# A change to a kernel

A Trainium2 kernel in Tile for eight cores. Each change is traced through the code before it is run; then its result is given, and at the end why.

## The inputs

From the reference program:

~~~python
kernel_name = 'mk_prb_d2_jaxref_r8_bf2dc6'
~~~

The reference program's inputs, by name, type and shape, before any split over the cores:

~~~text
L0_attn_x: bfloat16 [8, 512, 128]
L0_attn_W_in: bfloat16 [384, 128]
L0_attn_conv_w: bfloat16 [192, 1, 4]
L0_attn_conv_b: bfloat16 [192]
L0_attn_W_g: bfloat16 [384, 192]
L0_attn_b_g: bfloat16 [384]
L0_attn_forget_base: bfloat16 [192]
L0_attn_W_out: bfloat16 [128, 192]
L0_ffn_router_w: bfloat16 [128, 16]
L0_ffn_router_b: bfloat16 [16]
L0_ffn_w1: bfloat16 [16, 128, 256]
L0_ffn_b1: bfloat16 [16, 256]
L0_ffn_w2: bfloat16 [16, 256, 128]
L0_ffn_b2: bfloat16 [16, 128]
L1_attn_Wk: bfloat16 [128, 16]
L1_attn_Wv: bfloat16 [128, 16]
L1_attn_Wq: bfloat16 [8, 128, 16]
L1_attn_Wp: bfloat16 [128, 128]
L1_attn_bp: bfloat16 [128]
L1_ffn_Wg: bfloat16 [8, 128]
L1_ffn_W1: bfloat16 [8, 256, 128]
L1_ffn_b1: bfloat16 [8, 256]
L1_ffn_A1: bfloat16 [8, 16, 128]
L1_ffn_B1: bfloat16 [8, 256, 16]
L1_ffn_W2: bfloat16 [8, 128, 256]
L1_ffn_b2: bfloat16 [8, 128]
L1_ffn_A2: bfloat16 [8, 16, 256]
L1_ffn_B2: bfloat16 [8, 128, 16]
L1_ffn_W3: bfloat16 [8, 256, 128]
L1_ffn_b3: bfloat16 [8, 256]
L1_ffn_A3: bfloat16 [8, 16, 128]
L1_ffn_B3: bfloat16 [8, 256, 16]
~~~

## The kernel

This version passes the check below.

~~~python
import concourse.tile as tile
import concourse.bass as bass
from concourse import mybir
from concourse.masks import make_identity
from concourse.replica_groups import PhysicalAddress, get_dma_mask_from_physical, logical_to_physical_core_id
F32 = mybir.dt.float32
BF = mybir.dt.bfloat16
AF = mybir.ActivationFunctionType
ALU = mybir.AluOpType
AX = mybir.AxisListType
ALL8 = ("core_a", "core_b", "hbm")
def input_shard_spec():
    spec = {"L0_attn_x": (ALL8, None, None)}
    for n in ("W1", "A1", "B1", "W2", "A2", "B2", "W3", "A3", "B3"):
        spec["L1_ffn_" + n] = (ALL8, None, None)
    for n in ("b1", "b3"):
        spec["L1_ffn_" + n] = (ALL8, None)
    return spec
def kernel(tc, ins, outs):
    nc = tc.nc
    out = outs[0]
    with tc.tile_pool(name="const", bufs=1) as cp, \
         tc.tile_pool(name="work", bufs=2) as wp, \
         tc.tile_pool(name="ps", bufs=1, space=bass.MemoryType.PSUM) as pp:
        with tc.manual_schedule():
            body(tc, nc, ins, out, cp, wp, pp)
def body(tc, nc, ins, out, cp, wp, pp):
    PE, V, S, G, SY = nc.tensor, nc.vector, nc.scalar, nc.gpsimd, nc.sync
    def mm(o, l, r, start=False, stop=True):
        return PE.matmul(o, l, r, start=start, stop=stop, skip_group_check=True)
    cdram = nc.dram_tensor("c_scratch", [16, 512], BF)
    gdram = nc.dram_tensor("g_scratch", [8, 512], BF)
    def T(shape, dt, name, tag=None):
        return cp.tile(shape, dt, name=name, tag=tag or name)
    def mmps(shape=(128, 512), dt=F32, name="mm"):
        return pp.tile(list(shape), dt, name=name, tag="mm", bufs=3)
    def scps(name="sc"):
        return pp.tile([128, 2, 512], F32, name=name, tag="sc", bufs=2)
    I0 = lambda n: ins["L0_attn_" + n]
    F0 = lambda n: ins["L0_ffn_" + n]
    L = lambda n: ins["L1_ffn_" + n]
    flat = lambda a: a.rearrange("p a b -> p (a b)")
    tokn = lambda a: a.rearrange("p (q n) -> p n q", n=4)
    x_tok = T([128, 4, 128], BF, "x_tok")
    win_n = T([96, 4, 128], BF, "win_n")
    vcol = T([96, 2, 2], BF, "vcol")
    cw = T([96, 2, 4], BF, "cw")
    wg_n = T([96, 4, 192], BF, "wg_n")
    rw0 = T([128, 16], BF, "rw0")
    rb0 = T([128, 16], BF, "rb0")
    w1s = T([128, 16, 256], BF, "w1s")
    wbc = T([128, 16, 256], BF, "wbc")
    w2s = T([128, 16, 2, 128], BF, "w2s")
    wgT = T([97, 2, 384], BF, "wgT")
    wo_n = T([128, 192], BF, "wo_n")
    b2p = T([128, 128], BF, "b2p")
    ident = T([128, 128], BF, "ident")
    a13 = T([16, 2, 128], BF, "a13")
    bc13 = T([128, 2, 2], BF, "bc13")
    w1n = T([128, 2, 128], BF, "w1n")
    w3n = T([128, 2, 128], BF, "w3n")
    w2n = T([128, 256], BF, "w2n")
    a2 = T([16, 256], BF, "a2")
    b1n = T([128, 2, 16], BF, "b1n")
    b3n = T([128, 2, 16], BF, "b3n")
    b2n = T([128, 16], BF, "b2n")
    b2q = T([128, 128], BF, "b2q")
    wgn = T([8, 128], BF, "wgn")
    wqn = T([128, 8, 16], BF, "wqn")
    wkn = T([128, 16], BF, "wkn")
    wvn = T([128, 16], BF, "wvn")
    wpn = T([128, 128], BF, "wpn")
    SY.dma_start(out=x_tok[:], in_=I0("x")[0].rearrange("(p n) d -> p n d", n=4))
    S.dma_start(out=vcol[:, 0, :], in_=I0("forget_base").rearrange("(j p) -> p j", p=96))
    SY.dma_start(out=win_n[:], in_=I0("W_in").rearrange("(j p) d -> p j d", p=96))
    S.dma_start(out=cw[:], in_=I0("conv_w").rearrange("(j p) o k -> p j (o k)", p=96))
    SY.dma_start(out=rw0[:], in_=F0("router_w")[:, :])
    def ld_w1(e0, e1):
        SY.dma_start(out=w1s[1:128, e0:e1, :], in_=F0("w1")[e0:e1, 1:128].rearrange("e h i -> h e i"))
        SY.dma_start(out=wbc[1:128, e0:e1, :],
                     in_=F0("w1")[e0:e1, 0].rearrange("(o e) i -> o e i", o=1).to_broadcast([127, e1 - e0, 256]))
    def ld_w2(e0, e1):
        SY.dma_start(out=w2s[:, e0:e1], in_=F0("w2")[e0:e1].rearrange("e (p k) h -> p e k h", k=2))
    SY.dma_start(out=wg_n[:], in_=I0("W_g").rearrange("(j p) k -> p j k", p=96))
    SY.dma_start(out=w1s[0:1, :, :], in_=F0("b1").rearrange("(o e) i -> o e i", o=1))
    ld_w1(0, 2)
    SY.dma_start(out=rb0[:], in_=F0("router_b").rearrange("(o e) -> o e", o=1).to_broadcast([128, 16]))
    SY.dma_start(out=vcol[:, 1, :], in_=I0("conv_b").rearrange("(j p) -> p j", p=96))
    ld_w1(2, 6)
    SY.dma_start(out=wgT[96:97, 1, :], in_=I0("b_g").rearrange("(o c) -> o c", o=1))
    ld_w1(6, 11)
    SY.dma_start(out=wo_n[:], in_=I0("W_out")[:, :])
    ld_w1(11, 16)
    ld_w2(0, 5)
    ld_w2(5, 10)
    SY.dma_start(out=w2n[:], in_=L("W2")[0])
    SY.dma_start(out=a2[:], in_=L("A2")[0])
    SY.dma_start(out=b2n[:], in_=L("B2")[0])
    S.preload_act_table_set("natural_log_exp_and_others")
    make_identity(nc, ident[:])
    onep = T([128, 1], F32, "onep")
    rowsel = T([128, 2], F32, "rowsel")
    xnT = T([128, 516], BF, "xnT")
    xb0 = T([96, 512], BF, "xb0")
    xb1 = T([97, 512], BF, "xb1")
    w2f = T([128, 512], BF, "w2f")
    cT0 = T([128, 512], BF, "cT0")
    kone = T([128, 1], F32, "kone")
    jm = T([128, 4], F32, "jm")
    va = T([128, 4, 17], BF, "va")
    eps5 = T([128, 1], F32, "eps5")
    V.memset(eps5[:], 1e-5)
    V.memset(onep[:], 1.0 + 1e-6)
    V.memset(rowsel[:, 0:1], 1.0)
    V.memset(rowsel[:, 1:2], 0.0)
    V.memset(rowsel[0:1, 0:1], 0.0)
    V.memset(rowsel[0:1, 1:2], 1.0)
    V.memset(xnT[:, 0:4], 0.0)
    V.memset(flat(wbc[0:1, 0:6, :]).bitcast(F32), 0.0)
    V.memset(w2f[:].bitcast(F32), 0.0)
    V.tensor_reduce(jm[:], ident[:].rearrange("p (j r) -> p j r", r=32), axis=AX.X, op=ALU.add)
    V.tensor_reduce(kone[:], ident[:].rearrange("p (j r) -> p r j", r=32)[:, 16, :], axis=AX.X, op=ALU.add)
    V.memset(va[:], 1.0)
    jmb = T([128, 4], BF, "jmb")
    V.tensor_copy(jmb[:], jm[:])
    G.memset(cT0[:].bitcast(F32), 0.0)
    G.memset(xb1[96:97, :], 1.0)
    G.memset(b2p[:], 0.0)
    G.memset(b2q[:], 0.0)
    G.memset(flat(wbc[0:1, 6:16, :]).bitcast(F32), 0.0)
    def fill(n, w=512):
        t = mmps(name="fill")
        for i in range(n):
            mm(t[:, 0:w], ident[:], w2f[:, 0:w], start=True)
    warm = mmps(name="warm")
    for i in range(16):
        mm(warm[:, 0:128], ident[:], ident[:], start=True)
    class Router:
        def __init__(s, lg, E, topk, nm):
            s.lg, s.E, s.topk, s.nm = lg, E, topk, nm
            s.m8 = T([128, 4, 8], F32, "m8" + nm)
            s.ex = T([128, 4, E], F32, "ex" + nm)
            s.t2 = T([128, 4, E], F32, "t2" + nm)
            s.mk = T([128, 4, E], F32, "mk" + nm)
            s.dn = T([128, 4], F32, "dn" + nm)
            s.cb = T([128, 4, E], BF, "cbt" + nm)
        def bce(s, a):
            return a.to_broadcast([128, 4, s.E])
        def a0(s):
            for n in range(4):
                V.max(s.m8[:, n, :], s.lg[:, n, :])
            V.tensor_tensor(s.ex[:], s.lg[:], s.bce(s.m8[:, :, 0:1]), ALU.subtract)
        def a1(s):
            S.activation(s.ex[:], s.ex[:], AF.Tanh, scale=0.5)
            V.tensor_tensor(s.mk[:], s.lg[:], s.bce(s.m8[:, :, s.topk - 1:s.topk]), ALU.is_ge)
        def a1e(s):
            S.activation(s.ex[:], s.ex[:], AF.Exp)
            V.tensor_tensor(s.mk[:], s.lg[:], s.bce(s.m8[:, :, s.topk - 1:s.topk]), ALU.is_ge)
        def b(s):
            V.tensor_scalar(s.t2[:], s.ex[:], -1.0, 1.0, ALU.mult, ALU.add)
            V.reciprocal(s.t2[:], s.t2[:])
        def c0(s):
            V.scalar_tensor_tensor(s.ex[:], s.ex[:], 1.0, s.t2[:], ALU.add, ALU.mult)
            s.c0e()
        def c0e(s):
            V.tensor_tensor(s.ex[:], s.ex[:], s.mk[:], ALU.mult)
            V.tensor_reduce(s.dn[:], s.ex[:], axis=AX.X, op=ALU.add)
            V.reciprocal(s.dn[:], s.dn[:])
            V.tensor_tensor(s.cb[:], s.ex[:], s.bce(s.dn[:].rearrange("p (n o) -> p n o", o=1)), ALU.mult)
        def bcast(s, scratch, bc, e0, e1):
            src = scratch[e0:e1, :].rearrange("(o e) t -> o e t", o=1).to_broadcast([128, e1 - e0, 512])
            SY.dma_start(out=bc[:, e0:e1, :], in_=src)
    accY = pp.tile([128, 4, 128], F32, name="accY", tag="acc", bufs=1)
    xpT = T([128, 512], BF, "xpT")
    xr = xnT[:, 4:516]
    xrn = tokn(xr)
    diag = T([96, 2, 4, 96], BF, "diag")
    wgate = T([128, 2, 96], BF, "wgate")
    wconv = T([128, 2, 4, 96], BF, "wconv")
    sp = T([96, 4], F32, "sp")
    cal = T([96, 2], F32, "cal")
    cb96 = T([96, 2], F32, "cb96")
    lg0 = T([128, 4, 16], F32, "lg0")
    cb0 = T([128, 16, 512], BF, "cb0")
    r0 = Router(lg0, 16, 4, "r0")
    xbs = [xb0, xb1]
    hms = [wp.tile([128, 2, 512], BF, name="hm", tag="hm", bufs=16) for e in range(16)]
    hss = {}
    tfi = [T([96, 2, 512], F32, f"tfi{j}") for j in range(2)]
    us = [T([96, 512], BF, f"u{j}") for j in range(2)]
    tcs = [T([96, 512], F32, f"tc{j}") for j in range(2)]
    als = [T([96, 512], F32, f"al{j}") for j in range(2)]
    a2s = [T([96, 512], F32, f"a2t{j}") for j in range(2)]
    bes = [T([96, 512], BF, f"be{j}") for j in range(2)]
    hs_ = [T([96, 512], BF, f"h{j}") for j in range(2)]
    gt = T([96, 2, 512], BF, "gt")
    woT = T([96, 2, 128], BF, "woT")
    mine = T([128, 768], BF, "mine")
    wall = T([128, 8, 768], BF, "wall")
    bT = T([16, 640], BF, "bT")
    w13c = T([128, 2, 2, 128], BF, "w13c")
    a13c = T([16, 2, 128], BF, "a13c")
    wq4 = T([128, 2, 4, 32], BF, "wq4")
    wk4 = T([128, 4, 32], BF, "wk4")
    cmask = T([128, 128], BF, "cmask")
    cwide = T([128, 512], BF, "cwide")
    Mp = T([128, 4, 2, 128], BF, "Mp")
    gT = T([128, 512], BF, "gT")
    wgT1 = T([128, 8], BF, "wgT1")
    every = T([128, 2, 8, 256], BF, "every")
    x2T = T([128, 512], BF, "x2T")
    x2p = T([128, 512], BF, "x2p")
    ps = {}
    class Norm:
        def __init__(s, src, dst, dstp, nm):
            s.src, s.dst, s.dstp, s.nm = src, tokn(dst), tokn(dstp), nm
            s.st = [T([128, 2, 6], F32, f"st{nm}{h}") for h in range(2)]
            s.mv = [T([128, 2, 2], F32, f"mv{nm}{h}") for h in range(2)]
            s.rs = [T([128, 2], F32, f"rs{nm}{h}") for h in range(2)]
            s.xn = [T([128, 2, 128], BF, f"xn{nm}{h}") for h in range(2)]
            s.pt = {}
        def stats(s, h):
            for n in range(2):
                V.bn_stats(s.st[h][:, n, :], s.src[:, 2 * h + n, :])
            for n in range(2):
                V.bn_aggr(s.mv[h][:, n, :], s.st[h][:, n, :])
        def rstd(s, h):
            S.activation(s.rs[h][:], s.mv[h][:, :, 1], AF.Ln, bias=eps5[:, 0:1])
            S.activation(s.rs[h][:], s.rs[h][:], AF.Exp, scale=-0.5)
        def apply(s, h):
            for n in range(2):
                V.tensor_scalar(s.xn[h][:, n, :], s.src[:, 2 * h + n, :], s.mv[h][:, n, 0:1], s.rs[h][:, n:n + 1],
                                ALU.subtract, ALU.mult)
        def turn(s, h):
            s.pt[h] = mmps(shape=(128, 256), dt=BF, name="pt" + s.nm)
            for n in range(2):
                PE.transpose(s.pt[h][:, n * 128:(n + 1) * 128], s.xn[h][:, n, :], ident[:])
        def out(s, h, act):
            evac(S if act else V, s.dst[:, 2 * h:2 * h + 2, :], s.pt[h][:].rearrange("p (n q) -> p n q", n=2))
        def outp(s, h):
            V.tensor_scalar(s.dstp[:, 2 * h:2 * h + 2, :], s.pt[h][:].rearrange("p (n q) -> p n q", n=2),
                            rowsel[:, 0:1], rowsel[:, 1:2], ALU.mult, ALU.add)
    n0 = Norm(x_tok, xr, xpT[:], "0")
    n1 = Norm(accY, x2T[:], x2p[:], "1")
    def evac(eng, o, i):
        if eng is S:
            S.activation(o, i, AF.Copy)
        else:
            V.tensor_copy(o, i)
    def F(n):
        for i in range(n):
            mm(accY[:, 0, :], ident[:], w2f[:, 0:128])
    def SP_():
        S.activation(sp[:, 0:2], vcol[:, 0, :], AF.Abs)
        S.activation(sp[:, 0:2], sp[:, 0:2], AF.Exp, scale=-1.0)
        S.activation(sp[:, 0:2], sp[:, 0:2], AF.Ln, bias=1.0)
    def cal_():
        V.tensor_scalar(sp[:, 2:4], vcol[:, 0, :], 0.0, None, ALU.max)
        V.tensor_tensor(sp[:, 0:2], sp[:, 0:2], sp[:, 2:4], ALU.add)
        V.tensor_scalar(cal[:], sp[:, 0:2], -4.0, None, ALU.mult)
        V.tensor_copy(cb96[:], vcol[:, 1, :])
    def table(name):
        return lambda: S.preload_act_table_set(name)
    def res():
        mm(flat(accY[:]), ident[:], flat(x_tok[:]), start=True)
    def diag_(j):
        V.tensor_tensor(diag[:, j],
                        ident[0:96, 0:96].rearrange("p (o c) -> p o c", o=1).to_broadcast([96, 4, 96]),
                        cw[:, j].rearrange("p (k o) -> p k o", o=1).to_broadcast([96, 4, 96]), ALU.mult)
    def pd():
        for i, n in enumerate(("1", "3")):
            G.dma_start(out=(w1n, w3n)[i][:], in_=L("W" + n)[0].rearrange("(p k) d -> p k d", k=2))
            G.dma_start(out=(b1n, b3n)[i][:], in_=L("B" + n)[0].rearrange("(p k) r -> p k r", k=2))
            G.dma_start(out=bc13[:, i, :], in_=L("b" + n)[0].rearrange("(p k) -> p k", k=2))
            G.dma_start(out=a13[:, i, :], in_=L("A" + n)[0])
    def pg():
        p = ps["g"] = mmps(name="pg")
        for j in range(2):
            mm(p[:, j * 96:(j + 1) * 96], win_n[:, j, :], ident[0:96, 0:96], start=(j == 0))
    def wga():
        V.tensor_copy(flat(wgate[:]), ps["g"][:, 0:192])
    def pc():
        p = ps["c"] = scps(name="pc")
        for j in range(2):
            mm(p[:, j, 0:384], win_n[:, 2 + j, :], flat(diag[:, j]), start=True)
    def wcv():
        evac(S, wconv[:].rearrange("p j k c -> p j (k c)"), ps["c"][:, :, 0:384])
    def plg0():
        p = ps["lg"] = mmps(name="plg")
        for n in range(4):
            mm(p[:, n * 16:(n + 1) * 16], xrn[:, n, :], rw0[:], start=(n == 0))
    def lg():
        V.tensor_tensor(lg0[:], ps["lg"][:, 0:64].rearrange("p (n e) -> p n e", n=4),
                        rb0[:].rearrange("p (o e) -> p o e", o=1).to_broadcast([128, 4, 16]), ALU.add)
    def rT0():
        p = ps["rT"] = mmps(dt=BF, name="pcT0")
        for n in range(4):
            PE.transpose(p[0:16, n * 128:(n + 1) * 128], r0.cb[:, n, :], ident[:])
    def cTc():
        V.tensor_copy(tokn(cT0[0:16, :]), ps["rT"][0:16, :].rearrange("p (n q) -> p n q", n=4))
        SY.dma_start(out=cdram[:, :], in_=cT0[0:16, :])
        SY.dma_start(out=b2p[0:16, :], in_=F0("b2")[:, :])
        SY.dma_start(out=wqn[:], in_=ins["L1_attn_Wq"].rearrange("q c d -> c q d"))
        SY.dma_start(out=wkn[:], in_=ins["L1_attn_Wk"][:, :])
        SY.dma_start(out=wgn[:], in_=L("Wg")[:, :])
        r0.bcast(cdram, cb0, 0, 2)
        r0.bcast(cdram, cb0, 2, 6)
        ld_w2(10, 16)
        r0.bcast(cdram, cb0, 6, 11)
        r0.bcast(cdram, cb0, 11, 16)
        SY.dma_start(out=wvn[:], in_=ins["L1_attn_Wv"][:, :])
        SY.dma_start(out=wpn[:], in_=ins["L1_attn_Wp"][:, :])
        SY.dma_start(out=b2q[0:8, :], in_=L("b2")[:, :])
        SY.dma_start(out=b2q[8:9, :], in_=ins["L1_attn_bp"].rearrange("(o c) -> o c", o=1))
    def px(j):
        p = ps["x", j] = mmps(name="px")
        for k in range(4):
            mm(p[0:96, :], wconv[:, j, k, :], xnT[:, 1 + k:1 + k + 512], start=(k == 0))
    def xb(j):
        if j in (0, 1):
            V.tensor_scalar(xbs[j][0:96, :], ps["x", j][0:96, :], cb96[:, j:j + 1], None, ALU.add)
        else:
            S.activation(xbs[j][0:96, :], ps["x", j][0:96, :], AF.Identity, bias=cb96[:, j:j + 1])
    def pw(kb):
        p = ps["w", kb] = mmps(name="pw")
        for g in range(4):
            mm(p[0:96, g * 96:(g + 1) * 96], wg_n[:, g, kb * 96:(kb + 1) * 96], ident[0:96, 0:96], start=(g == 0))
    def wg(kb):
        evac(V if kb in (1,) else S, wgT[0:96, kb, :], ps["w", kb][0:96, 0:384])
    def ga(j):
        p = ps["f", j] = scps(name="pfi")
        for i in range(2):
            mm(p[0:96, i, :], wgT[0:96, 0, i * 192 + j * 96:i * 192 + (j + 1) * 96], xb0[:], start=True)
            mm(p[0:96, i, :], wgT[0:97, 1, i * 192 + j * 96:i * 192 + (j + 1) * 96], xb1[:])
    def TF(j):
        S.activation(tfi[j][:], ps["f", j][0:96], AF.Tanh, scale=0.5)
    def u(j):
        V.scalar_tensor_tensor(us[j][:], tfi[j][:, 1, :], 1.0, xbs[j][0:96, :], ALU.add, ALU.mult)
    def tc_(j):
        G.tensor_scalar(tcs[j][:], tfi[j][:, 0, :], 1.0, cal[:, j:j + 1], ALU.add, ALU.mult)
    def pgt():
        p = ps["gt"] = scps(name="pgt")
        for j in range(2):
            mm(p[0:96, j, :], wgate[:, j, :], xr, start=True)
    def GT():
        S.activation(gt[:], ps["gt"][0:96], AF.Gelu)
    def w1(e):
        (V if e in (0, 1) else G).tensor_tensor(w1s[:, e, :], w1s[:, e, :], wbc[:, e, :], ALU.subtract)
    def H(e):
        p = ps["h", e] = scps(name="ph")
        for k in range(2):
            mm(p[:, k, :], w1s[:, e, k::2], xpT[:], start=True)
    def GE(e):
        S.activation(hms[e][:], ps["h", e][:], AF.Gelu)
    def s_(e, k):
        (G if (e, k) in ((2, 1), (3, 1), (5, 1), (6, 1), (8, 1), (9, 1), (10, 1), (12, 1), (13, 1)) else V).tensor_tensor(hms[e][:, k, :], hms[e][:, k, :], cb0[:, e, :], ALU.mult)
    def acc(h, src, w):
        for n in (2 * h, 2 * h + 1):
            mm(accY[:, n, :], src[:, n, :], w)
    def o_(e, k, h):
        acc(h, tokn(hms[e][:, k, :]), w2s[:, e, k, :])
    def AL(j):
        S.activation(als[j][:], tcs[j][:], AF.Exp)
    def A2(j):
        V.tensor_tensor(a2s[j][:], als[j][:], als[j][:], ALU.mult)
    def LN(j):
        S.activation(a2s[j][:], a2s[j][:], AF.Ln, bias=onep[0:96, 0:1], scale=-1.0)
    def BE(j):
        S.activation(bes[j][:], a2s[j][:], AF.Exp, scale=0.5)
    def SU(j):
        V.tensor_tensor(us[j][:], us[j][:], bes[j][:], ALU.mult)
    def SC(j):
        V.tensor_tensor_scan(hs_[j][:], als[j][:], us[j][:], 0.0, ALU.mult, ALU.add)
    def SG(j):
        V.tensor_tensor(hs_[j][:], hs_[j][:], gt[:, j, :], ALU.mult)
    def SO(j, h):
        acc(h, tokn(hs_[j][:]), woT[:, j, :])
    def b2(h):
        acc(h, tokn(cT0[:]), b2p[:])
    def pb():
        p = ps["b"] = mmps(name="pbt")
        for i, bn in enumerate((b1n, b3n)):
            for k in range(2):
                mm(p[0:16, i * 256 + k * 128:i * 256 + (k + 1) * 128], bn[:, k, :], ident[:], start=(i == 0 and k == 0))
    def bt():
        evac(V, bT[:, 0:512], ps["b"][0:16, :])
    def pb2():
        p = ps["b2"] = mmps(name="pbt2")
        mm(p[0:16, 0:128], b2n[:], ident[:], start=True)
    def bt2():
        V.tensor_copy(bT[:, 512:640], ps["b2"][0:16, 0:128])
    def po():
        p = ps["po"] = mmps(name="po")
        for kb in range(2):
            mm(p[0:96, kb * 128:(kb + 1) * 128], wo_n[:, kb * 96:(kb + 1) * 96], ident[:], start=(kb == 0))
    def wo():
        V.tensor_scalar(flat(woT[:]), ps["po"][0:96, 0:256], 0.5, None, ALU.mult)
    def wc():
        for i, wn in enumerate((w1n, w3n)):
            V.tensor_tensor(w13c[:, i], wn[:], wn[:, :, 0:1].to_broadcast([128, 2, 128]), ALU.subtract)
            V.tensor_copy(w13c[:, i, :, 0], bc13[:, i, :])
    def ac():
        V.tensor_tensor(a13c[:], a13[:], a13[:, :, 0:1].to_broadcast([16, 2, 128]), ALU.subtract)
    def p13():
        p = ps["13"] = mmps(name="pw13")
        for i in range(2):
            for k in range(2):
                mm(p[:, i * 256 + k * 128:i * 256 + (k + 1) * 128], w13c[:, i, k, :], ident[:],
                   start=(i == 0 and k == 0))
            mm(p[:, i * 256:(i + 1) * 256], a13c[:, i, :], bT[:, i * 256:(i + 1) * 256])
    def mi():
        V.tensor_copy(mine[:, 0:512], ps["13"][:])
    def p2():
        p = ps["2"] = mmps(name="pw2")
        for k in range(2):
            o = p[:, k * 128:(k + 1) * 128]
            mm(o, w2n[:, k::2], ident[:], start=(k == 0))
            mm(o, a2[:, k::2], bT[:, 512:640])
    def mi2():
        V.tensor_copy(mine[:, 512:768], ps["2"][:, 0:256])
    def c1():
        G.memset(wq4[:], 0.0)
        G.memset(wk4[:], 0.0)
        G.memset(cmask[:], 0.0)
        G.affine_select(out=cmask[:], in_=cmask[:], compare_op=ALU.is_ge, fill=-30000.0, base=0,
                        pattern=[[-1, 128]], channel_multiplier=1)
        G.memset(cwide[:], 0.0)
        G.affine_select(out=cwide[:, 384:512], in_=cwide[:, 384:512], compare_op=ALU.is_ge, fill=-30000.0, base=0,
                        pattern=[[-1, 128]], channel_multiplier=1)
        G.memset(Mp[:].rearrange("p a b c -> p (a b c)").bitcast(F32), 0.0)
        G.memset(gT[:].bitcast(F32), 0.0)
        G.memset(gT[0:9, :], 1.0)
    def c2():
        G.tensor_copy(wq4[:, :, :, 0:16], wqn[:].rearrange("c (g j) d -> c g j d", g=2))
        G.tensor_copy(wk4[:, :, 0:16], wkn[:].rearrange("c (o d) -> c o d", o=1).to_broadcast([128, 4, 16]))
    def zero():
        G.memset(every[:].rearrange("p a b c -> p (a b c)").bitcast(F32), 0.0)
    def pz():
        p = ps["z"] = mmps(name="pz")
        mm(p[:, 0:8], wgn[:], ident[0:8, 0:8], start=True)
    def wt():
        V.tensor_copy(wgT1[:], ps["z"][:, 0:8])
    order = """
        BN_1 res zero SP BN_0 F_3 pg RS_1 diag_0 RS_0 diag_1 pd TG AP_1 F_11 pc AP_0 TP_1 wga pw_0 w1_0 wcv TP_0
        xp_1 xp_0 CP_1 cal CP_0 F_7 H_0 w1_1 wg_0 plg pgt GE_0 lg ra px_0 w1_3 GT H_1 w1_4 xb_0 rt H_3 w1_2 GE_1
        rb px_1 w1_6 GE_3 rc w1_8 H_6 c1 po H_8 GE_6 wo rT xb_1 GE_8 H_2 cTc pw_1 GE_2 H_4 wg_1 w1_13 GE_4 F_3
        ga_0 w1_14 ac wc w1_9 ga_1 TF_0 w1_7 w1_5 pb2 pb TF_1 u_0 H_7 tc_0 bt pz b2_1 b2_0 GE_7 c2 H_5 wt s_1_1
        w1_10 s_1_0 GE_5 o_1_1_0 o_1_1_1 s_0_1 tc_1 H_13 u_1 o_0_1_0 w1_12 o_1_0_1 TLN H_9 s_2_0 s_4_1 s_5_1
        o_2_0_0 o_2_0_1 s_4_0 o_0_1_1 o_4_1_0 s_3_0 o_1_0_0 o_4_0_1 AL_1 o_4_0_0 s_5_0 o_4_1_1 s_3_1 o_3_0_0
        s_0_0 o_5_1_1 AL_0 o_5_0_0 o_3_0_1 A2_1 o_5_1_0 o_0_0_0 o_0_0_1 o_5_0_1 A2_0 s_2_1 LN_1 o_3_1_0 o_3_1_1
        s_8_0 LN_0 s_7_0 s_6_1 F_6 o_8_0_0 o_8_0_1 bt2 o_2_1_0 BE_1 s_7_1 o_2_1_1 p2 s_6_0 BE_0 SU_1 o_7_1_0
        w1_11 o_7_0_0 mi2 o_7_1_1 TLG o_6_0_0 o_6_1_0 SC_1 s_8_1 o_7_0_1 o_6_1_1 p13 SU_0 GE_13 w1_15 o_6_0_1
        o_8_1_1 SG_1 o_8_1_0 mi SO_1_0 GE_9 SO_1_1 s_13_1 H_15 s_13_0 SC_0 o_13_0_0 GE_15 o_13_0_1 H_12 trig
        s_9_1 o_13_1_1 s_9_0 o_13_1_0 GE_12 H_14 s_15_0 s_15_1 o_9_0_1 o_15_0_0 GE_14 SG_0 o_9_1_0 o_9_1_1
        s_12_1 H_10 s_12_0 SO_0_0 o_12_0_1 GE_10 s_14_1 SO_0_1 H_11 s_14_0 o_12_1_0 o_14_1_1 GE_11 o_14_0_0
        s_10_0 s_10_1 o_14_1_0 o_12_1_1 o_9_0_0 o_15_0_1 o_10_0_0 o_10_0_1 o_15_1_0 TL2 s_11_1 o_14_0_1 o_12_0_0
        o_15_1_1 s_11_0 o_10_1_1 o_11_1_1 o_11_1_0 o_10_1_0 o_11_0_1 o_11_0_0 B2_0 B2_1 R2_0 A3_0 R2_1 A3_1
        fill_3 T3_0 X3_0 fill_1 T3_1 C3_0 X3_1 C3_1
    """
    with tc.collective(replica_groups=[list(range(8))], shared_outs=[wall[:]], sems=1) as cc:
        (recv,) = cc.sems
        def trig():
            cc.remote_dma_broadcast_einops(wall[:], mine[:], remote_sem=recv, repeat="R p f -> S p R f")
        steps = dict(F=F, SP=SP_, TG=table("gelu_and_others"), TL2=table("natural_log_exp_and_others"), TLN=table("natural_log_exp_and_others"),
                     TLG=table("gelu_and_others"), TS=table("silu_and_others"), BN=n0.stats, RS=n0.rstd,
                     AP=n0.apply, TP=n0.turn, CP=lambda h: n0.out(h, h in (0, 1)), xp=n0.outp, B2=n1.stats,
                     R2=n1.rstd, A3=n1.apply, T3=n1.turn, C3=lambda h: n1.out(h, True), X3=n1.outp, res=res, diag=diag_, pg=pg,
                     wga=wga, pc=pc, wcv=wcv, plg=plg0, lg=lg, ra=r0.a0, rt=r0.a1, rb=r0.b, rc=r0.c0, rT=rT0, cTc=cTc,
                     px=px, xb=xb, pw=pw, wg=wg, cal=cal_, pd=pd, ga=ga, TF=TF, u=u, tc=tc_, pgt=pgt, GT=GT, w1=w1, H=H, GE=GE,
                     s=s_, o=o_, AL=AL, A2=A2, LN=LN, BE=BE, SU=SU, SC=SC, SG=SG, SO=SO, b2=b2, pb=pb, bt=bt, pb2=pb2,
                     bt2=bt2, po=po, wo=wo, wc=wc, ac=ac, p13=p13, mi=mi, p2=p2, mi2=mi2, trig=trig, c1=c1, c2=c2,
                     zero=zero, pz=pz, wt=wt, fill=fill)
        for step in order.split():
            name, *args = step.split("_")
            steps[name](*map(int, args))
        cc.wait_inc(recv, 16, acquire=[wall[:]])
    x2n = tokn(x2T[:])
    lg1 = T([128, 4, 8], F32, "lg1")
    Q4 = T([128, 2, 512], BF, "Q4")
    Q4a = T([128, 2, 512], BF, "Q4a")
    K4 = T([128, 512], BF, "K4")
    Kj = T([128, 4, 512], BF, "Kj")
    gb = T([128, 8, 512], BF, "gb", "wbc")
    xg = T([128, 8, 512], BF, "xg", "w1s")
    OT = T([128, 512], BF, "OT")
    Pts = {tb: T([128, 4 * (tb + 1) * 256], BF, f"Pt{tb}") for tb in range(4)}
    s1m = [wp.tile([128, 2, 512], BF, name=f"s1_{e}", tag="hm", bufs=16) for e in range(8)]
    gga = T([128, 8, 2, 512], BF, "gga", "cb0")
    gg = [gga[:, e] for e in range(8)]
    hc = {}
    gTn, OTn = tokn(gT[:]), tokn(OT[:])
    r1 = Router(lg1, 8, 2, "r1")
    fins = [T([128, 2, 128], BF, f"fin{i}") for i in range(2)]
    scale = 128.0 ** -0.5
    units = [(3, ((g, j),)) for g in range(2) for j in range(4)]
    units += [(2, ((g, j),)) for g in range(2) for j in range(4)]
    units += [(1, ((0, j), (1, j))) for j in range(4)]
    units += [(0, tuple((g, j) for j in range(4))) for g in range(2)]
    def plg():
        p = ps["lg"] = mmps(name="plg1")
        for n in range(4):
            mm(p[:, n * 8:(n + 1) * 8], x2n[:, n, :], wgT1[:], start=(n == 0))
    def lgc():
        V.tensor_copy(flat(lg1[:]), ps["lg"][:, 0:32])
    def pk():
        p = ps["k"] = mmps(name="pk")
        mm(p[:], wk4[:].rearrange("p a b -> p (a b)"), x2T[:], start=True)
    def K4_():
        S.activation(K4[:], ps["k"][:], AF.Identity, bias=kone[:, 0:1])
    def pq():
        p = ps["q"] = scps(name="pq")
        for g in range(2):
            mm(p[:, g, :], wq4[:, g].rearrange("p a b -> p (a b)"), x2T[:], start=True)
    def Q4_(i):
        if i == 0:
            S.activation(Q4[:], ps["q"][:], AF.Copy)
        elif i == 1:
            S.activation(Q4[:, 0, :], ps["q"][:, 0, :], AF.Copy)
        else:
            V.tensor_copy(Q4[:, 1, :], ps["q"][:, 1, :])
    def pvv():
        p = ps["v"] = mmps(name="pvv")
        for sb in range(4):
            mm(p[:, sb * 16:(sb + 1) * 16], x2T[:, sb * 128:(sb + 1) * 128], wvn[:], start=(sb == 0))
    def va_():
        V.tensor_copy(va[:, :, 0:16], ps["v"][:, 0:64].rearrange("p (a b) -> p a b", a=4))
    def rT():
        p = ps["rT"] = mmps(dt=BF, name="pcT1")
        for n in range(4):
            PE.transpose(p[0:8, n * 128:(n + 1) * 128], r1.cb[:, n, :], ident[:])
    def gTc():
        V.tensor_copy(tokn(gT[0:8, :]), ps["rT"][0:8, :].rearrange("p (n q) -> p n q", n=4))
        SY.dma_start(out=gdram[:, :], in_=gT[0:8, :])
        for e0, e1 in ((0, 2), (2, 5), (5, 8)):
            r1.bcast(gdram, gb, e0, e1)
    NORM2 = 60.0 / scale
    qsq = T([128, 2, 512], BF, "qsq")
    ksq = T([128, 512], BF, "ksq")
    nind = T([128, 36], BF, "nind")
    nflag = T([1, 1], mybir.dt.int32, "nflag")
    def QS():
        G.tensor_tensor(qsq[:], Q4[:], Q4[:], ALU.mult)
    def KS():
        G.tensor_tensor(ksq[:], K4[:], K4[:], ALU.mult)
    def NM():
        p = ps["nm"] = mmps(name="pnm")
        for g in range(2):
            for b in range(4):
                c = (g * 4 + b) * 4
                mm(p[:, c:c + 4], qsq[:, g, b * 128:(b + 1) * 128], jmb[:], start=(c == 0))
        for b in range(4):
            mm(p[:, 32 + b:33 + b], ksq[:, b * 128:(b + 1) * 128], jmb[:, 0:1])
    def NR():
        V.tensor_scalar(nind[:], ps["nm"][:, 0:36], NORM2, 1.0, ALU.is_le, ALU.not_equal)
    def NT():
        p = ps["nt"] = mmps(name="pnt")
        mm(p[0:1, 0:36], va[:, 0, 16:17], nind[:], start=True)
    def NF():
        V.tensor_reduce(nflag[:], ps["nt"][0:1, 0:36], axis=AX.X, op=ALU.max)
    def FBK():
        ET = mybir.EngineType
        val = nc.values_load(nflag[0:1, 0:1], engines=[ET.PE, ET.DVE, ET.Activation, ET.Pool], min_val=0,
                             max_val=128, skip_runtime_bounds_check_because="a count of at most 128 rows")
        with tc.If(val > 0):
            S.preload_act_table_set("exp_and_others")
            for j in range(4):
                V.tensor_scalar(Kj[:, j, :], K4[:], jm[:, j:j + 1], None, ALU.mult)
            for u in range(len(units)):
                UP(u)
                UD(u)
            for tb in range(4):
                QP(tb)
                QD(tb)
                parts = s2n[tb]
                for i in range(parts):
                    S2(tb, i, Q4a)
                    EX(tb, i)
                    if s2view(tb, i)[2] == tb + 1:
                        for q in range(2):
                            AF_(tb, i, q)
                PV(tb)
                OD(tb)
                PT(tb)
                OC(tb)
            S.preload_act_table_set("silu_and_others")
    def H1(e):
        p = ps["h1", e] = scps(name="p1")
        for k in range(2):
            mm(p[:, k, :], wall[:, e, k * 128:(k + 1) * 128], x2p[:], start=True)
    def SI(e):
        S.activation(s1m[e][:], ps["h1", e][:], AF.Silu)
    def TL():
        S.preload_act_table_set("silu_and_others")
    def UP(u):
        tb, heads = units[u]
        w = (tb + 1) * 128
        p = ps["u", u] = mmps(name="s1")
        if len(heads) == 1:
            g, j = heads[0]
            mm(p[:, 0:w], Q4[:, g, tb * 128:w], Kj[:, j, 0:w], start=True)
            return
        p3 = p[:, 0:len(heads) * w].rearrange("p (h w) -> p h w", w=w)
        mm(p3[:, :, tb * 128:w], ident[:],
           cmask[:].rearrange("p (o c) -> p o c", o=1).to_broadcast([128, len(heads), 128]), start=True)
        for i, (g, j) in enumerate(heads):
            mm(p[:, i * w:(i + 1) * w], Q4[:, g, tb * 128:w], Kj[:, j, 0:w])
    def UD(u):
        tb, heads = units[u]
        w = (tb + 1) * 128
        p = ps["u", u]
        g, j = heads[0]
        if len(heads) == 1:
            trash = wp.tile([128, 512], BF, name="trash", tag="trash", bufs=2)
            V.tensor_tensor_reduce(trash[:, 0:w], p[:, 0:w], cwide[:, 384 - tb * 128:512], -1.0, 60000.0,
                                   ALU.add, ALU.min, Mp[:, tb, g, 32 * j + 16:32 * j + 17])
            return
        o = Mp[:, tb, g, 16::32] if len(heads) == 4 else Mp[:, tb, g:g + len(heads), 32 * j + 16]
        V.tensor_reduce(o, p[:, 0:len(heads) * w].rearrange("p (h w) -> p h w", w=w), axis=AX.X, op=ALU.max,
                        negate=True)
    def QP(tb):
        p = ps["m", tb] = mmps(name="pm")
        for g in range(2):
            mm(p[:, g * 128:(g + 1) * 128], Mp[:, tb, g, :], ident[:], start=(g == 0))
    def QD(tb):
        ts = slice(tb * 128, (tb + 1) * 128)
        V.tensor_tensor(Q4a[:, :, ts], Q4[:, :, ts], ps["m", tb][:, 0:256].rearrange("p (g t) -> p g t", g=2),
                        ALU.add)
    s2n = (2, 2, 4, 4)
    def s2view(tb, i):
        if tb == 3:
            return 2 * (i // 2), 2 * (i % 2), 2 * (i % 2) + 2
        if tb == 2:
            return 2 * (i % 2), 0 if i < 2 else 2, 2 if i < 2 else 3
        return 2 * i, 0, tb + 1
    def S2(tb, i, qt=Q4):
        ts = slice(tb * 128, (tb + 1) * 128)
        p = ps["s2", tb, i] = scps(name="s2")
        j0, s0, s1 = s2view(tb, i)
        for b in range(s1 - s0):
            for q in range(2):
                r = slice(32 * (j0 + q), 32 * (j0 + q) + 32)
                mm(p[:, q, b * 256:(b + 1) * 256], K4[r, (s0 + b) * 128:(s0 + b + 1) * 128], qt[r, :, ts],
                   start=(b == 0))
    def EX(tb, i):
        p = ps["s2", tb, i]
        j0, s0, s1 = s2view(tb, i)
        w = (s1 - s0) * 256
        S.activation(Pts[tb][:].rearrange("p (j c) -> p j c", j=4)[:, j0:j0 + 2, s0 * 256:s1 * 256], p[:, :, 0:w],
                     AF.Exp, scale=scale)
    def AF_(tb, i, q):
        j = s2view(tb, i)[0] + q
        r = Pts[tb][:].rearrange("p (j s h t) -> p j s h t", j=4, s=tb + 1, h=2)[:, j, tb]
        G.affine_select(out=r, in_=r, compare_op=ALU.is_ge, fill=0.0, base=0,
                        pattern=[[0, 2], [1, 128]], channel_multiplier=-1)
    def PV(tb):
        Pt = Pts[tb][:].rearrange("p (j s g t) -> p j s g t", j=4, s=tb + 1, g=2)
        p = ps["o", tb] = mmps(name="pO")
        for h in range(8):
            g, j = divmod(h, 4)
            for sb in range(tb + 1):
                mm(p[:, h * 17:(h + 1) * 17], Pt[:, j, sb, g, :], va[:, sb, :], start=(h == 0 and sb == 0))
    recs = [T([128, 8, 1], F32, f"rec{tb}") for tb in range(4)]
    On = [T([128, 8, 16], BF, f"On{tb}") for tb in range(4)]
    def OD(tb):
        pOv = ps["o", tb][:, 0:136].rearrange("p (h c) -> p h c", h=8)
        V.reciprocal(recs[tb][:], pOv[:, :, 16:17])
        V.tensor_tensor(On[tb][:], pOv[:, :, 0:16], recs[tb][:].to_broadcast([128, 8, 16]), ALU.mult)
    def PT(tb):
        p = ps["ot", tb] = mmps(dt=BF, name="pot")
        PE.transpose(p[:, 0:128], On[tb][:].rearrange("p a b -> p (a b)"), ident[:])
    def OC(tb):
        V.tensor_copy(OT[:, tb * 128:(tb + 1) * 128], ps["ot", tb][:, 0:128])
    def GB(e):
        p = ps["gb", e] = mmps(name="pgb")
        mm(p[:], ident[0:8, e:e + 1].to_broadcast([8, 128]), gT[0:8, :], start=True)
    def XG(e):
        if e in (0, 1, 2, 3):
            V.tensor_tensor(xg[:, e, :], x2p[:], ps["gb", e][:], ALU.mult)
        else:
            (G if e in (5, 6) else V).tensor_tensor(xg[:, e, :], x2p[:], gb[:, e, :], ALU.mult)
    def HP(e, k):
        p = ps["h3", e, k] = mmps(name="p3")
        mm(p[:], wall[:, e, 256 + k * 128:256 + (k + 1) * 128], xg[:, e, :], start=True)
    def HV(e, k):
        if e not in hc:
            hc[e] = wp.tile([128, 2, 512], BF, name="hc", tag="hs", bufs=6)
        V.tensor_copy(hc[e][:, k, :], ps["h3", e, k][:])
    def GM(e, k):
        (G if e in (5, 6) else V).tensor_tensor(gg[e][:, k, :], gg[e][:, k, :], gb[:, e, :], ALU.mult)
    def HA(e):
        p = ps["h3", e] = scps(name="p3a")
        for k in range(2):
            mm(p[:, k, :], wall[:, e, 256 + k * 128:256 + (k + 1) * 128], xg[:, e, :], start=True)
    def HC(e):
        hc[e] = wp.tile([128, 2, 512], BF, name="hc", tag="hs", bufs=6)
        S.activation(hc[e][:], ps["h3", e][:], AF.Copy)
    def GG(e, k):
        if e in hc:
            (G if e in (2, 3) else V).tensor_tensor(gg[e][:, k, :], hc[e][:, k, :], s1m[e][:, k, :], ALU.mult)
        else:
            V.tensor_tensor(gg[e][:, k, :], ps["h3", e, k][:], s1m[e][:, k, :], ALU.mult)
    def HO(e, k, h):
        acc(h, tokn(gg[e][:, k, :]), wall[:, e, 512 + k * 128:512 + (k + 1) * 128])
    def WP(h):
        acc(h, OTn, wpn[:])
    def BQ(h):
        acc(h, gTn, b2q[:])
    def FA():
        S.activation(fins[0][:], accY[:, 0:2, :], AF.Copy)
    def FB():
        V.tensor_copy(fins[1][:], accY[:, 2:4, :])
    steps = dict(plg=plg, lgc=lgc, pk=pk, K4=K4_, pq=pq, Q4=Q4_, pvv=pvv, va=va_, ra=r1.a0, rt=r1.a1e,
                 rc0=r1.c0e, rT=rT, gTc=gTc, H1=H1, SI=SI, TL=TL, QS=QS, KS=KS, NM=NM, NR=NR, NT=NT, NF=NF, FBK=FBK,
                 S2=S2, EX=EX, AF=AF_, PV=PV, OD=OD, PT=PT, OC=OC, GB=GB, XG=XG, HP=HP, HV=HV, GM=GM, HA=HA, HC=HC,
                 GG=GG, HO=HO, WP=WP, BQ=BQ, FA=FA, FB=FB)
    order = """
        pk pq K4 plg pvv Q4_0 lgc va KS ra rt S2_0_1 S2_1_1 QS rc0 EX_0_1 EX_1_1 S2_3_3 rT EX_3_3 gTc S2_3_1
        AF_1_1_0 GB_3 EX_3_1 AF_1_1_1 S2_3_2 XG_3 AF_3_3_0 GB_2 BQ_1 AF_0_1_1 GB_1 EX_3_2 XG_2 S2_3_0
        AF_3_1_1 NM AF_0_1_0 XG_1 BQ_0 EX_3_0 AF_3_1_0 HP_2_0 S2_2_0 NR AF_3_3_1 HP_1_0 HV_2_0 HP_1_1 EX_2_0
        S2_1_0 HV_1_0 PV_3 EX_1_0 HV_1_1 S2_2_2 HP_3_0 OD_3 NT EX_2_2 HV_3_0 AF_1_0_0 S2_2_3 HP_2_1 EX_2_3
        AF_1_0_1 S2_2_1 NF HV_2_1 AF_2_2_1 PT_3 GB_0 EX_2_1 AF_2_3_0 S2_0_0 OC_3 AF_2_2_0 PV_1 XG_0 AF_2_3_1
        HP_3_1 EX_0_0 OD_1 XG_6 H1_0 TL HV_3_1 HP_0_1 HP_0_0 HV_0_1 H1_5 XG_5 PV_2 HV_0_0 SI_0 HP_6_0 XG_7
        AF_0_0_1 HP_5_1 OD_2 AF_0_0_0 SI_5 H1_6 GG_0_1 GG_0_0 HP_5_0 SI_6 HO_0_1_1 XG_4 H1_3 GG_5_1 HO_0_1_0
        HO_0_0_0 SI_3 HO_0_0_1 GG_5_0 H1_7 HO_5_1_1 GG_6_0 HO_5_1_0 SI_7 HO_5_0_0 GG_3_0 H1_1 HO_6_0_0
        HO_6_0_1 SI_1 PV_0 PT_2 PT_1 GG_3_1 H1_2 OD_0 OC_2 HO_3_0_1 HO_5_0_1 OC_1 SI_2 PT_0 H1_4 GG_1_1 OC_0
        HP_6_1 GG_1_0 SI_4 HP_7_1 GG_2_1 GG_6_1 HO_1_1_0 HO_1_0_0 HP_4_0 HO_1_0_1 GG_7_1 HO_3_1_1 HO_6_1_1
        HO_6_1_0 GG_2_0 HP_4_1 GG_4_0 HO_2_1_0 HO_7_1_0 HO_7_1_1 HO_2_1_1 GG_4_1 FBK WP_0 HO_4_0_1 HO_4_0_0
        HP_7_0 HO_2_0_0 HO_4_1_0 GG_7_0 HO_4_1_1 HO_2_0_1 HO_3_0_0 WP_1 HO_1_1_1 HO_3_1_0 HO_7_0_1 HO_7_0_0
        FA FB
    """
    with tc.collective(replica_groups=[list(range(8))], shared_outs=[every[:]], sems=2) as cc:
        for step in order.split():
            name, *args = step.split("_")
            steps[name](*map(int, args))
        fl = [f[:].rearrange("p a b -> p (a b)") for f in fins]
        for arm in tc.SwitchCoreId([mybir.EngineType.Pool]):
            rank = arm.logical % 8
            phys = [logical_to_physical_core_id(arm.logical - rank + r, arm.node_id_4, trn_type="TRN2")
                    for r in range(8)]
            masks = [get_dma_mask_from_physical(phys[r], phys[0]) for r in range(8)]
            if rank == 0:
                cc.wait_entry_barrier(synchronizes=[every[:]])
                for i in range(2):
                    G.tensor_copy(every[:, i, 0, :], fl[i])
                for i in range(2):
                    cc.wait_inc(cc.sems[i], sum(bin(m).count("1") for m in masks[1:]), acquire=[every[:, i]])
            else:
                pa = PhysicalAddress.from_phys(phys[0], node_id=arm.node_id_4)
                for i in range(2):
                    cc.remote_dma(every[:, i, rank], fl[i], remote_sem=cc.sems[i], pid=pa.pnc,
                                  routing_id=pa.rid, dma_engine_mask=masks[rank])
    ov = out.rearrange("r (p i n) d -> i p r (n d)", i=2, n=2)
    for i in range(2):
        SY.dma_start(out=ov[i], in_=every[:, i])
~~~

## The check

Each version is built for the chip and then run in the instruction-level simulator with its race detector on. The run must end, and the outputs must be finite and agree with the reference within bounds. A version can fail by a data race, a semaphore race, a deadlock, NaN or inf, wrong values, a read of memory that it has not written, or a refusal by the build. The simulator fills memory that was never written with NaN and refuses most reads of bytes that still belong to an earlier tile. Tile gives a tile its slot at its first write; tiles of one tag take their slots in the order in which the code first writes them, while other ready work may be reordered; a deadlock over slots is found when the kernel is built. The race detector takes semaphore waits and drains, with what follows from them, as order. Queue order serves between TensorE's matmuls and transposes, except in the row-tile case below; on another engine it does not order a compute instruction's write after an earlier compute instruction's read, whatever the distance. It also counts as data races, when nothing orders them, two engines on one PSUM bank and 32-partition quadrant, reads included; two matmuls from different row tiles of one tiling mode into one bank and quadrant; and two Pool instructions in which different Q7 cores both read or both write the same 16 partitions, the cores being counted from each operand's start partition. A wait on an engine's compute instruction covers its earlier compute instructions. Most reads of SBUF or PSUM bytes last written under another tensor's name are refused, padding included.

## Change 1, to the kernel above

~~~diff
--- before.py
+++ after.py
@@ -455,7 +455,7 @@
         s_12_1 H_10 s_12_0 SO_0_0 o_12_0_1 GE_10 s_14_1 SO_0_1 H_11 s_14_0 o_12_1_0 o_14_1_1 GE_11 o_14_0_0
         s_10_0 s_10_1 o_14_1_0 o_12_1_1 o_9_0_0 o_15_0_1 o_10_0_0 o_10_0_1 o_15_1_0 TL2 s_11_1 o_14_0_1 o_12_0_0
         o_15_1_1 s_11_0 o_10_1_1 o_11_1_1 o_11_1_0 o_10_1_0 o_11_0_1 o_11_0_0 B2_0 B2_1 R2_0 A3_0 R2_1 A3_1
-        fill_3 T3_0 X3_0 fill_1 T3_1 C3_0 X3_1 C3_1
+        fill_3 T3_0 C3_0 F_2 T3_1 C3_1 F_3
     """
     with tc.collective(replica_groups=[list(range(8))], shared_outs=[wall[:]], sems=1) as cc:
         (recv,) = cc.sems
@@ -505,6 +505,8 @@
     def pk():
         p = ps["k"] = mmps(name="pk")
         mm(p[:], wk4[:].rearrange("p a b -> p (a b)"), x2T[:], start=True)
+    def x2p_():
+        V.tensor_scalar(x2p[:], x2T[:], rowsel[:, 0:1], rowsel[:, 1:2], ALU.mult, ALU.add)
     def K4_():
         S.activation(K4[:], ps["k"][:], AF.Identity, bias=kone[:, 0:1])
     def pq():
@@ -674,10 +676,10 @@
         p = ps["gb", e] = mmps(name="pgb")
         mm(p[:], ident[0:8, e:e + 1].to_broadcast([8, 128]), gT[0:8, :], start=True)
     def XG(e):
-        if e in (0, 1, 2, 3):
+        if e in (0, 1):
             V.tensor_tensor(xg[:, e, :], x2p[:], ps["gb", e][:], ALU.mult)
         else:
-            (G if e in (5, 6) else V).tensor_tensor(xg[:, e, :], x2p[:], gb[:, e, :], ALU.mult)
+            (G if e in (3, 4, 6) else V).tensor_tensor(xg[:, e, :], x2p[:], gb[:, e, :], ALU.mult)
     def HP(e, k):
         p = ps["h3", e, k] = mmps(name="p3")
         mm(p[:], wall[:, e, 256 + k * 128:256 + (k + 1) * 128], xg[:, e, :], start=True)
@@ -686,7 +688,7 @@
             hc[e] = wp.tile([128, 2, 512], BF, name="hc", tag="hs", bufs=6)
         V.tensor_copy(hc[e][:, k, :], ps["h3", e, k][:])
     def GM(e, k):
-        (G if e in (5, 6) else V).tensor_tensor(gg[e][:, k, :], gg[e][:, k, :], gb[:, e, :], ALU.mult)
+        (G if e in (3, 4, 6) else V).tensor_tensor(gg[e][:, k, :], gg[e][:, k, :], gb[:, e, :], ALU.mult)
     def HA(e):
         p = ps["h3", e] = scps(name="p3a")
         for k in range(2):
@@ -709,24 +711,24 @@
         S.activation(fins[0][:], accY[:, 0:2, :], AF.Copy)
     def FB():
         V.tensor_copy(fins[1][:], accY[:, 2:4, :])
-    steps = dict(plg=plg, lgc=lgc, pk=pk, K4=K4_, pq=pq, Q4=Q4_, pvv=pvv, va=va_, ra=r1.a0, rt=r1.a1e,
+    steps = dict(F=F, x2p=x2p_, plg=plg, lgc=lgc, pk=pk, K4=K4_, pq=pq, Q4=Q4_, pvv=pvv, va=va_, ra=r1.a0, rt=r1.a1e,
                  rc0=r1.c0e, rT=rT, gTc=gTc, H1=H1, SI=SI, TL=TL, QS=QS, KS=KS, NM=NM, NR=NR, NT=NT, NF=NF, FBK=FBK,
                  S2=S2, EX=EX, AF=AF_, PV=PV, OD=OD, PT=PT, OC=OC, GB=GB, XG=XG, HP=HP, HV=HV, GM=GM, HA=HA, HC=HC,
                  GG=GG, HO=HO, WP=WP, BQ=BQ, FA=FA, FB=FB)
     order = """
-        pk pq K4 plg pvv Q4_0 lgc va KS ra rt S2_0_1 S2_1_1 QS rc0 EX_0_1 EX_1_1 S2_3_3 rT EX_3_3 gTc S2_3_1
-        AF_1_1_0 GB_3 EX_3_1 AF_1_1_1 S2_3_2 XG_3 AF_3_3_0 GB_2 BQ_1 AF_0_1_1 GB_1 EX_3_2 XG_2 S2_3_0
-        AF_3_1_1 NM AF_0_1_0 XG_1 BQ_0 EX_3_0 AF_3_1_0 HP_2_0 S2_2_0 NR AF_3_3_1 HP_1_0 HV_2_0 HP_1_1 EX_2_0
-        S2_1_0 HV_1_0 PV_3 EX_1_0 HV_1_1 S2_2_2 HP_3_0 OD_3 NT EX_2_2 HV_3_0 AF_1_0_0 S2_2_3 HP_2_1 EX_2_3
-        AF_1_0_1 S2_2_1 NF HV_2_1 AF_2_2_1 PT_3 GB_0 EX_2_1 AF_2_3_0 S2_0_0 OC_3 AF_2_2_0 PV_1 XG_0 AF_2_3_1
-        HP_3_1 EX_0_0 OD_1 XG_6 H1_0 TL HV_3_1 HP_0_1 HP_0_0 HV_0_1 H1_5 XG_5 PV_2 HV_0_0 SI_0 HP_6_0 XG_7
-        AF_0_0_1 HP_5_1 OD_2 AF_0_0_0 SI_5 H1_6 GG_0_1 GG_0_0 HP_5_0 SI_6 HO_0_1_1 XG_4 H1_3 GG_5_1 HO_0_1_0
-        HO_0_0_0 SI_3 HO_0_0_1 GG_5_0 H1_7 HO_5_1_1 GG_6_0 HO_5_1_0 SI_7 HO_5_0_0 GG_3_0 H1_1 HO_6_0_0
-        HO_6_0_1 SI_1 PV_0 PT_2 PT_1 GG_3_1 H1_2 OD_0 OC_2 HO_3_0_1 HO_5_0_1 OC_1 SI_2 PT_0 H1_4 GG_1_1 OC_0
-        HP_6_1 GG_1_0 SI_4 HP_7_1 GG_2_1 GG_6_1 HO_1_1_0 HO_1_0_0 HP_4_0 HO_1_0_1 GG_7_1 HO_3_1_1 HO_6_1_1
-        HO_6_1_0 GG_2_0 HP_4_1 GG_4_0 HO_2_1_0 HO_7_1_0 HO_7_1_1 HO_2_1_1 GG_4_1 FBK WP_0 HO_4_0_1 HO_4_0_0
-        HP_7_0 HO_2_0_0 HO_4_1_0 GG_7_0 HO_4_1_1 HO_2_0_1 HO_3_0_0 WP_1 HO_1_1_1 HO_3_1_0 HO_7_0_1 HO_7_0_0
-        FA FB
+        x2p pk pq K4 plg pvv Q4_0 lgc va KS ra rt F_12 S2_0_0 S2_1_1 QS rc0 EX_0_0 EX_1_1 F_6 S2_2_2 rT
+        EX_2_2 gTc F_3 S2_2_3 EX_2_3 AF_0_0_0 F_2 S2_1_0 NM AF_1_1_0 EX_1_0 GB_1 AF_2_3_0 NR S2_3_2 AF_2_3_1
+        XG_1 BQ_0 NT GB_0 EX_3_2 AF_2_2_0 S2_2_0 NF AF_1_0_0 XG_0 HP_1_1 AF_1_0_1 HP_1_0 EX_2_0 HV_1_1
+        AF_1_1_1 BQ_1 S2_2_1 AF_2_2_1 HP_0_1 HV_1_0 AF_0_0_1 EX_2_1 HP_0_0 S2_3_3 HV_0_1 PV_1 EX_3_3 HV_0_0
+        S2_3_1 PV_2 OD_1 EX_3_1 S2_3_0 AF_3_3_1 OD_2 PT_1 AF_3_3_0 XG_2 XG_3 EX_3_0 F_4 PT_2 S2_0_1 OC_1
+        OC_2 HP_2_1 HP_2_0 EX_0_1 HV_2_1 H1_0 AF_3_1_0 AF_3_1_1 TL HV_2_0 HP_3_1 AF_0_1_0 HP_3_0 HV_3_1 H1_1
+        XG_6 PV_3 HV_3_0 SI_0 XG_4 XG_7 HP_6_0 OD_3 HP_6_1 SI_1 H1_6 GG_0_1 AF_0_1_1 GG_0_0 HP_7_0 SI_6
+        HO_0_1_0 XG_5 H1_3 GG_1_1 HO_0_0_0 GG_1_0 HO_0_0_1 SI_3 HO_1_1_0 GG_6_1 H1_2 HO_1_0_0 GG_6_0
+        HO_1_0_1 SI_2 HO_6_1_0 GG_3_1 H1_7 HO_6_0_0 PT_3 PV_0 SI_7 OC_3 HO_6_0_1 HO_0_1_1 GG_2_1 OD_0
+        HO_6_1_1 HO_3_1_1 HO_3_1_0 H1_5 GG_7_0 H1_4 GG_2_0 SI_5 PT_0 HO_7_0_0 HP_7_1 OC_0 HO_7_0_1 SI_4
+        HP_5_1 GG_7_1 GG_3_0 FBK WP_1 HO_2_0_1 HO_2_0_0 HP_4_0 GG_5_1 HO_7_1_1 HO_7_1_0 WP_0 GG_4_0 HP_4_1
+        HO_5_1_0 HO_3_0_0 HO_3_0_1 GG_4_1 HP_5_0 HO_4_0_1 HO_4_0_0 GG_5_0 HO_5_1_1 HO_2_1_1 HO_4_1_0
+        HO_4_1_1 HO_2_1_0 HO_1_1_1 HO_5_0_1 HO_5_0_0 FA FB
     """
     with tc.collective(replica_groups=[list(range(8))], shared_outs=[every[:]], sems=2) as cc:
         for step in order.split():
~~~

### Trace

1. The hunks, in order.
   - The first order ends `fill_3 T3_0 C3_0 F_2 T3_1 C3_1 F_3`. X3 and `fill_1` go, and F writes accY late.
   - `x2p_` is new: V writes x2p from x2T.
   - XG uses PSUM gates only for e 0 and 1. Pool takes e 3, 4 and 6, and V takes the rest.
   - GM's engine set changes, but GM is in no order.
   - `steps` gains F and x2p.
   - The second order is rewritten. It touches tags mm (3 slots) and sc (2 slots), plus accY, Pts, hc, gg, xg and OT.

2. Does F damage accY after the layer-0 sum? F runs `mm(accY[:, 0, :], ident[:], w2f[:, 0:128])` without start. w2f is zeroed by `V.memset(w2f[:].bitcast(F32), 0.0)` and never written again. `res` started the bank and set the bits on all columns, so each F adds 0.0. The PSUM page says a matmul without first_mm adds where the bit is set. There is no later start on accY.

   Could F collide with a reader? B2_0, B2_1, A3_0 and A3_1 read accY on V and stand before F_2. Tile tracks the bank, so the PE write waits for them. The next reads are FA and FB, at the very end. F is harmless.

3. Who writes x2p now? `V.tensor_scalar(x2p[:], x2T[:], rowsel[:, 0:1], rowsel[:, 1:2], ALU.mult, ALU.add)` writes all 512 columns. x2T is filled by C3_0 (n 0 and 1) and C3_1 (n 2 and 3) through tokn, columns n::4, so all four residues are covered. Partition 0 gets 0*x+1 = 1; the others get x*1+0. The old X3 took the same bf16 values from the transpose, so the values match. The operands are bf16 SBUF with fp32 [128,1] scalars, all starting at partition 0. x2p is the first step, ahead of every XG and H1.

4. XG sources. GB_1 and GB_0 precede XG_1 and XG_0, so `ps["gb", e]` exists for both. XG_2 to XG_7 read gb, which the three bcasts in gTc fill over 0-2, 2-5 and 5-8. gTc stands before all of them. gb is the bf16 copy of the same gT. The Pool ops read SBUF only (x2p, gb) and write xg from partition 0, so core ranges agree between these Pool instructions. The GpSimd no-PSUM rule of the Trainium skill's PSUM page is respected, since e 3, 4 and 6 take the gb branch.

5. Attention coverage.
   - S2 pairs: 0_0, 1_1, 2_2, 2_3, 1_0, 3_2, 2_0, 2_1, 3_3, 3_1, 3_0, 0_1. That is twelve, matching s2n = 2+2+4+4, each with its EX.
   - AF is needed for tb 0 and 1 with all i, tb 2 with i 2 and 3, tb 3 with i 1 and 3, each with q 0 and 1: sixteen. The list holds 0_0_0, 1_1_0, 2_3_0, 2_3_1, 2_2_0, 1_0_0, 1_0_1, 1_1_1, 2_2_1, 0_0_1, 3_3_1, 3_3_0, 3_1_0, 3_1_1, 0_1_0, 0_1_1: sixteen, each after its EX.
   - PV_1 follows AF_1_1_1, PV_2 follows AF_2_2_1, PV_3 follows AF_3_1_1, and PV_0 follows AF_0_1_1 and EX_0_1. No unmasked or unwritten block of Pts is read.
   - OD, PT and OC follow their PV for each tb. OC_0 is the last, before WP_1 and WP_0.

6. Expert coverage. HP has 16 entries, each after its XG: HP_5_1 follows XG_5, HP_7_0 follows XG_7, HP_4_0 follows XG_4. HV covers 1, 0, 2 and 3, both halves each, so `e in hc` holds for those four when GG runs; 4 to 7 read PSUM on V. GG on Pool for e 2 and 3 reads hc and s1m, both SBUF.

   Every GG follows its SI: SI_1 before GG_1_1, SI_2 before GG_2_1, SI_5 before GG_5_1, SI_4 before GG_4_0. HO counts four per expert, 32 in all; the late ones are HO_1_1_1, HO_5_0_1 and HO_5_0_0, and GG_5_0 is ahead of the last two. BQ and WP appear twice each. The sum is complete.

7. Could a slot of tag mm deadlock? Live tiles by order:
   - k; then lg and v; then rT; nm and gb1; nt and gb0.
   - h1_1 and h1_0; h1_0 and h0_1; h0_1 and h0_0; h0_0 and o1; o1 and o2; ot1 and ot2.
   - 2_1 and 2_0; 3_1 and 3_0; 3_0 and o3; o3 and 6_0; 6_0 and 6_1; then HP_7_0 makes three.
   - GG_6_1 and GG_6_0 empty two. PT_3 and PV_0 make 7_0, ot3 and o0: three. OC_3, OD_0 and GG_7_0 free all.
   - PT_0 and HP_7_1, OC_0, HP_5_1 leaves 7_1 and 5_1; GG_7_1 leaves 5_1.

   It never exceeds three. Tag sc: S2_0_0 and S2_1_1 are two; later H1_0 with H1_1, SI_0 and SI_1 before H1_6 and H1_3; H1_5 and H1_4 after SI_7. It never exceeds two.

8. One thing is new: h3 (5,1) is live across FBK, because GG_5_1 stands after it. Inside the If, UP then UD, QP then QD, PV then OD, PT then OC each take one mm tile and free it, so the two free slots serve if slots come from the pool of free ones. A strict rotation would put the third UP on the slot of (5,1), whose reader lies behind the If, and the build would find a cycle. Slots are taken from a free pool, so two remain usable. All sc tiles are consumed by SI_4 before FBK. After FBK come HP_4_0 with 5_1, GG_5_1, then HP_4_1 and HP_5_0: at most two live.

9. FBK content: Kj, Mp, Q4a, Pts, On and OT are all rewritten inside, and OT is next read by WP, after it. The flag chain runs QS and KS, NM, NR, NT, NF, all before FBK. va is ready from `va_`. The Exp table set stays active until TL, which follows EX_0_1, the last EX; SI_0 comes after TL. FBK restores silu, and only FA's Copy follows.

10. Row tiles: S2 for q 0 and 1 writes different banks of its sc tile, and the two blocks b of one q share a row tile. Slot reuse waits on the EX that reads it. GB has K = 8 in row tile 0 alone; its mm slot is reused after XG. F uses all 128 rows. HV, GG and OD readers share a bank with no other live tile. Pool's AF and XG touch tiles tracked by Tile. No unordered pair is seen.

11. Forecast: every consumer has its producer earlier and the slot counts fit. The riskiest new access is the PSUM tile held over FBK, closed by each inner tile being consumed by its UD, QD, OD or OC at once, with two slots free; the remaining doubt is a deadlock there at build. A pass is expected.

Verdict before the run: it passes the check (chance of passing: 84 in 100).

### Result

The version deadlocked.

~~~text
concourse.bass_interp.DeadlockException: Deadlock detected!
Tile s1_1269 (needed by I-1263, BassTileConditionalBlock from kernel.py::566) is waiting for a slot of tag 'mm' of pool 'ps' (bufs=3); only 1 of that tag's slots is held (by p3_1253), but this control-flow block can't start until as many are free as its body uses.
If the tiles on a line above must be live at the same time, raise bufs= for their tag or give some of them another tag.
Core 0, ins I-1568, InstMatmult from kernel.py::30 deadlocked waiting for instruction I-1396, InstTensorCopy from kernel.py::674 to complete in instruction I-1568
Core 0, ins I-1568, InstMatmult from kernel.py::30 deadlocked waiting for instruction I-1496, InstTensorCopy from kernel.py::674 to complete in instruction I-1568
Core 0, ins I-1568, InstMatmult from kernel.py::30 deadlocked waiting for instruction I-1263, BassTileConditionalBlock from kernel.py::566 to start in instruction I-1568
Core 0, ins I-1569, InstMatmult from kernel.py::30 deadlocked waiting for in
~~~

## Trying a fix

The message says the If block I-1263 (line 566) cannot start: its body's tile s1_1269 needs tag mm, bufs=3, and p3_1253 holds one slot. The block asks at its start for as many free slots as its body uses; two free were not enough, so it wants all three. In the new order HP_5_1 stands before FBK and its only reader, GG_5_1, after it. The slot is therefore freed only behind the block. Matmul I-1568 waits for the block and for line 674, the OT copies of OC; it is likely in WP_1. A repair can free that slot before FBK. GG_5_1 can go there: HP_5_1 and SI_5 both precede it. This keeps the early matmul. All other mm tiles, and all sc tiles, are already read before FBK.

~~~diff
--- before.py
+++ after.py
@@ -727,5 +727,5 @@
         HO_1_0_1 SI_2 HO_6_1_0 GG_3_1 H1_7 HO_6_0_0 PT_3 PV_0 SI_7 OC_3 HO_6_0_1 HO_0_1_1 GG_2_1 OD_0
         HO_6_1_1 HO_3_1_1 HO_3_1_0 H1_5 GG_7_0 H1_4 GG_2_0 SI_5 PT_0 HO_7_0_0 HP_7_1 OC_0 HO_7_0_1 SI_4
-        HP_5_1 GG_7_1 GG_3_0 FBK WP_1 HO_2_0_1 HO_2_0_0 HP_4_0 GG_5_1 HO_7_1_1 HO_7_1_0 WP_0 GG_4_0 HP_4_1
+        HP_5_1 GG_7_1 GG_3_0 GG_5_1 FBK WP_1 HO_2_0_1 HO_2_0_0 HP_4_0 HO_7_1_1 HO_7_1_0 WP_0 GG_4_0 HP_4_1
         HO_5_1_0 HO_3_0_0 HO_3_0_1 GG_4_1 HP_5_0 HO_4_0_1 HO_4_0_0 GG_5_0 HO_5_1_1 HO_2_1_1 HO_4_1_0
         HO_4_1_1 HO_2_1_0 HO_1_1_1 HO_5_0_1 HO_5_0_0 FA FB
~~~

With GG_5_1 ahead of FBK, no mm or sc tile is live across the block, so all three mm slots are free when it starts. GG_5_1 writes only gg[5], which the block never touches, and HO_5_1_0 still follows it. After FBK only HP_4_0, then HP_4_1 and HP_5_0, take slots, at most two together. The remaining risk is a race in the rewritten order that the deadlock hid; the recount shows none. Chance of passing: 90 in 100.

The patched version passed the check.

The passed check confirms that reading h3 (5,1) ahead of the block cures the fault; the patched version was not run on a chip. The rest of the reordering stays. Given up is the placement of `GG_5_1` behind `FBK`, so the block's start now waits for that read. Moving `HP_5_1` behind `FBK` would free the slot too, but no run tested it.

## Why change 1 failed

The deciding rule is in the message: a block "can't start until as many are free as its body uses". The body writes 22 `UP` tiles and four each from `QP`, `PV` and `PT`, 34 in all. It counts as using every slot of the tag, although each tile is read soon after it is written.

The first kernel met this demand. Each `HP` tile written before `FBK` was also read before it, and `HP_7_0` came after the block.

On a chip. The build stops while the instructions are being ordered, so no program exists and nothing reaches a chip.

The trace in hindsight. Step 8 went wrong. It found the right tile, "h3 (5,1) is live across FBK", and even described a cycle. It then closed the matter with "Slots are taken from a free pool, so two remain usable". That assumed the block's tiles take slots one by one as they would outside. No line supports it: the block is scheduled as one unit, and its slot demand must be met before it starts.

Step 7 counted a peak of three live tiles correctly, but its list stops before the If. Step 11 did name a deadlock there as the remaining doubt, yet it repeated the false argument: "the slot counts fit" is false, since two free slots are one short of the three that the block needs.

To carry over. When a reordering moves a conditional block, or moves a tile's write or last read past one, list the tiles of each pool tag that are written before it, last read after it and not used inside it, and compare the slots they leave with all the slots its body uses, not with how many it holds at one moment.
